# A change to a kernel

A Trainium2 kernel in raw Bass. Each change is traced through the code before it is run; then its result is given, and at the end why.

## The inputs

From the reference program:

~~~python
kernel_name = 'mk_perceiver_d1_seqx_r4_3c84a5'
~~~

The reference program's inputs, by name, type and shape:

~~~text
x: float32 [1, 128, 256]
ctx_1024: float32 [1, 12544, 256]
L0_xattn_Wq: float32 [256, 256]
L0_xattn_bq: float32 [256]
L0_xattn_Wk: float32 [256, 256]
L0_xattn_bk: float32 [256]
L0_xattn_Wv: float32 [256, 256]
L0_xattn_bv: float32 [256]
L0_xattn_Wo: float32 [256, 256]
L0_xattn_bo: float32 [256]
L0_attn_wg_w: float32 [256, 256]
L0_attn_wg_b: float32 [256]
L0_attn_wq_w: float32 [256, 256]
L0_attn_wq_b: float32 [256]
L0_attn_wk_w: float32 [256, 256]
L0_attn_wk_b: float32 [256]
L0_attn_wv_w: float32 [256, 256]
L0_attn_wv_b: float32 [256]
L0_attn_out_w: float32 [256, 256]
L0_attn_out_b: float32 [256]
L0_ffn_attn_norm_w: float32 [256]
L0_ffn_ffn_norm_w: float32 [256]
L0_ffn_wq: float32 [256, 256]
L0_ffn_wk: float32 [256, 256]
L0_ffn_wv: float32 [256, 256]
L0_ffn_wo: float32 [256, 256]
L0_ffn_router_w: float32 [256, 8]
L0_ffn_w1: float32 [8, 256, 512]
L0_ffn_w3: float32 [8, 256, 512]
L0_ffn_w2: float32 [8, 512, 256]
L0_ffn_freqs_cis: float32 [512, 16]
~~~

## The kernel

This version passes the check below. Parts that the changes do not touch are left out, as marked.

~~~python
from contextlib import ExitStack
import concourse.bass as bass
from concourse import mybir
F32 = mybir.dt.float32
F32R = mybir.dt.float32r
I32 = mybir.dt.int32
ALU = mybir.AluOpType
ACT = mybir.ActivationFunctionType
AX_X = mybir.AxisListType.X
P = 128
D = 256
DC = D // P
H = 16
HD = D // H
VW = HD + 1
PAIRS = H // 2
KEYS = 12544
SK = 256
NS = KEYS // SK
BS = 4
NB = NS // BS
LONGEST = NS - (NB - 1) * BS
LAG = BS + 1
LAST = NS - 1 + LAG
RING = 8
VRING = 10
CRING = 4
EARLY = 3
UNITS = 8
GROUPS = 4
GH = H // GROUPS
PROBS = 12
EXPERTS = 8
INNER = 512
IC = INNER // P
SCALE = 0.25
MASKED = -4.0e9
EPS_LN, EPS_RMS, EPS_Z = 1e-5, 1e-6, 1e-6
WEIGHTS = ["xq", "xk", "xv", "xo", "aq", "ak", "av", "ag", "ao", "fq", "fk", "fv", "fo"]
BIASES = ["bxq", "bxv", "bxo", "baq", "bak", "bav", "bag", "bao", "anw", "fnw"]
C_ID, C_BM, C_CA, C_HM, C_LT = 0, 128, 256, 384, 392
C_N = C_LT + EXPERTS * EXPERTS
def block_of(n):
    return min(n // BS, NB - 1)
def first_step(b):
    return b * BS
def last_step(b):
    return NS - 1 if b == NB - 1 else b * BS + BS - 1
COUNTING = [
    "ch_ready",
    "cl_ready",
    "k_done",
    "kh_ready",
    "kl_ready",
    "kt_load0",
    "kt_load1",
    "v_done",
    "k_half",
    "v_half",
    "val_ready",
    "mx_done",
    "mx_read",
    "mparts_ready",
    "bmax_ready",
    "mt_done",
    "mt_read",
    "max_rows",
    "sc_done",
    "exp_ready",
    "pv_done",
    "part_ready",
# ... lines 72 to 74 left out
ONCE = [
# ... lines 76 to 88 left out
LOADS = ["ld_x", "ld_const", "ld_q", "ld_k", "ld_v", "ld_ctx0", "ld_ctx1", "ld_ctx2", "ld_ctx3", "ld_small", "ld_tail",
         "ld_experts0", "ld_experts1", "ld_experts2", "ld_experts3", "experts_loaded", "stored"]
def perceiver_layer(nc, dr, out):
    ctx = ExitStack()
    with ctx:
        def sb(name, shape, dt=F32):
            return ctx.enter_context(nc.sbuf_tensor(name, shape, dt))
        S = {n: ctx.enter_context(nc.semaphore(n)) for n in COUNTING + ONCE + LOADS + ["dve_chain"]}
# ... lines 97 to 102 left out
        ident_r = sb("ident_r", [P, P], F32R)
# ... lines 104 to 111 left out
        stepmax = sb("stepmax", [P, LONGEST, H])
# ... lines 113 to 115 left out
        ARENA = 187 * 1024 - 128
# ... lines 117 to 120 left out
        def place(name, shape, dt=F32):
            size = 4
            for n in shape[1:]:
                size *= n
            h = nc.alloc_sbuf_tensor_at(name, shape, dt, offset=at[0])
            at[0] += (size + 31) // 32 * 32
            assert at[0] <= arena_end, (name, at[0] - arena_end)
            return h
        kT = place("kT", [P, RING, PAIRS, SK], F32R)
        val = place("val", [P, VRING, 2, H, VW])
        qmat = [place(f"qmat{i}", [P, PAIRS, P], F32R) for i in range(2)]
        qM = place("qM", [P, PAIRS, P], F32R)
        probs_start = at[0]
        probs = [place(f"probs{i}", [P, GH, P]) for i in range(PROBS)]
# ... lines 135 to 141 left out
        parts = place("parts", [P, NB, GROUPS * P])
# ... lines 143 to 169 left out
        oT = place("oT", [P, GROUPS, P])
        vaug = place("vaug", [P, H, VW])
        kvr = place("kvr", [P, DC, P + H // DC])
        x1, x2, xl, hres = (place(n, [P, D]) for n in ("x1", "x2", "xl", "hres"))
        fin = place("fin", [P, D])
        share = place("share", [P, EXPERTS, 1])
        tparts = place("tparts", [P, 2, DC, P], F32R)
        B = [ctx.enter_context(nc.psum_tensor(f"bank{i}", [P, 512], F32)) for i in range(2)]
        mx = ctx.enter_context(nc.psum_tensor("maxima", [P, 1024], F32))
        mx_bank = [mx[:, 0:512], mx[:, 512:1024]]
        B = B + mx_bank + [ctx.enter_context(nc.psum_tensor(f"bank{i}", [P, 512], F32)) for i in range(4, 8)]
        k_bank, v_bank, sc_bank, pv_bank = B[0], B[1], B[4:7], B[7]
        turn_bank = [B[1], B[2], B[3], B[0]]
        ident = const[:, C_ID:C_ID + P]
        def bv(first, n=1):
            i = BIASES.index(first)
            return bias[:, i:i + n, :]
        def per_head(v, n):
            return v.unsqueeze(2).broadcast_to([v.shape[0], v.shape[1], n])
        def over_heads(v, n):
            return v.unsqueeze(1).broadcast_to([v.shape[0], n, v.shape[1]])
        block = ctx.enter_context(nc.Block())
        @block.sync
        def _(sp):
            def weight(name):
                return w[name][:, :, :], dr["w_" + name].rearrange("(c p) n -> p c n", p=P)
            def ctx_load(n):
                if n >= CRING:
                    sp.wait_ge(S["cl_ready"], n - CRING + 1)
                sp.dma_start(ctxT[n % CRING][:, :, :], dr["ctxT"][n]).then_inc(S[f"ld_ctx{n % CRING}"], 16)
            def keys_place(n):
                sp.wait_ge(S["kl_ready"], n + 1)
                sp.wait_ge(S["pool_kt"], min(n + 1, RING))
                if n >= RING:
                    sp.wait_ge(S["sc_done"], 8 * (n - RING) + 8)
                for a in range(2 if n else 1):
                    for seg, part in enumerate((0, 1, 0)):
                        row = 64 * a + HD * seg
                        sp.dma_start(kT[row:row + HD, n % RING, :, :].bitcast(F32).rearrange("d (i t) k -> d i (t k)", t=2),
                                     kst[n % 2][64 * a:64 * a + 64, part, :].bitcast(F32)
                                     ).then_inc(S[f"kt_load{n % 2}"], 16)
            def max_rows(b):
                sp.wait_ge(S["mt_read"], b + 1)
                sp.wait_ge(S["pool_qmat"], min(b, 1) + 1)
                if b >= 2:
                    sp.wait_ge(S["sc_done"], 8 * last_step(b - 2) + 8)
                for a in range(2):
                    row = 64 * a + 3 * HD
                    sp.dma_start(qmat[b % 2][row:row + 2, :, :].bitcast(F32),
                                 maxT[2 * PAIRS * a:2 * PAIRS * (a + 1), :].bitcast(F32)
                                 ).then_inc(S["max_rows"], 16)
# ... lines 221 to 227 left out
            biases = bias[:, :, :].rearrange("p n d -> p (n d)")
            sp.dma_start(biases[:, 0:early], dr["biases"][0:early].partition_broadcast(P)).then_inc(S["ld_q"], 16)
            ctx_load(1)
            sp.dma_start(*weight("xv")).then_inc(S["ld_v"], 16)
            for n in range(2, CRING):
                ctx_load(n)
            for t in range(-2, NS + 1):
# ... lines 235 to 241 left out
                if t == LAG:
                    sp.dma_start(biases[:, early:], dr["biases"][early:].partition_broadcast(P)).then_inc(S["ld_small"], 16)
                    sp.dma_start(router[:, :, :], dr["router"].rearrange("(c p) n -> p c n", p=P)).then_inc(S["ld_small"], 16)
                    sp.dma_start(freqs[:, :], dr["freqs"][0:P, :]).then_inc(S["ld_small"], 16)
# ... lines 246 to 268 left out
        def _(pool):
            def context_low(n):
                pool.wait_ge(S["ch_ready"], n + 1)
                pool.tensor_tensor(cparts[n % 2][:, 1, :, :], ctxT[n % CRING][:, :, :],
                                   cparts[n % 2][:, 0, :, :].bitcast(F32), ALU.subtract
                                   ).then_inc(S["cl_ready"], 1)
            def key_ones(r):
                pool.memset(kT[:, r, :, :].bitcast(F32), 1.0).then_inc(S["pool_kt"], 1)
            def queries(b):
                if b == 0:
                    pool.wait_ge(S["dve_q0"], 1)
                    pool.wait_ge(S["act_q0"], 1)
                pool.tensor_copy(qmat[b][:, :, :], qM[:, :, :]).then_inc(S["pool_qmat"], 1)
            pool.memset(qparts[:, :, :, 3, :].bitcast(F32), 0.0)
            pool.memset(maxparts[:, :, :, :].bitcast(F32), 0.0)
            pool.memset(ones[:, :], 1.0)
            pool.memset(val[:, :, :, :, HD:VW], 1.0).then_inc(S["pool_setup"], 1)
            key_ones(0)
            context_low(0)
# ... lines 288 to 303 left out
        def _(act):
            def context_high(n):
                act.wait_ge(S[f"ld_ctx{n % CRING}"], 16 * (n // CRING) + 16)
                if n >= 2:
                    act.wait_ge(S["v_done"], n - 1)
                act.activation(cparts[n % 2][:, 0, :, :], ctxT[n % CRING][:, :, :], ACT.Copy
                               ).then_inc(S["ch_ready"], 1)
            def keys_high(n):
                act.wait_ge(S["k_done"], n + 1)
                if n >= 2:
                    act.wait_ge(S[f"kt_load{n % 2}"], 96 * (n // 2))
                for t in range(2):
                    last = act.activation(kst[n % 2][:, 0, t * SK:(t + 1) * SK], k_bank[:, t * SK:(t + 1) * SK],
                                          ACT.Identity, bias=kbias[:, t:t + 1])
                last.then_inc(S["kh_ready"], 1)
            def values_out(n):
                act.wait_ge(S["v_done"], n + 1)
                if n >= VRING:
                    act.wait_ge(S["pv_done"], 2 * (n - VRING) + 2)
                act.activation(val[:, n % VRING, :, :, 0:HD].rearrange("p j h d -> p (j h) d"),
                               v_bank[:, :].rearrange("p (g d) -> p g d", d=HD), ACT.Copy).then_inc(S["val_ready"], 1)
            def first_keys_half():
                act.wait_ge(S["kl_ready"], 1)
                act.wait_ge(S["pool_kt"], 1)
                for seg, part in enumerate((0, 1, 0)):
                    row = 64 + HD * seg
                    act.dma_start(kT[row:row + HD, 0, :, :].bitcast(F32).rearrange("d (i t) k -> d i (t k)", t=2),
                                  kst[0][64:128, part, :].bitcast(F32)).then_inc(S["kt_load0"], 16)
            def exponential(n, q):
                k = 8 * n + q
                act.wait_ge(S["sc_done"], k + 1)
                if k >= PROBS:
                    act.wait_ge(S["pv_done"], (k - PROBS) // GROUPS + 1)
                act.activation(probs[k % PROBS][:, :, :], sc_bank[k % 3][:, :].rearrange("p (h q) -> p h q", q=P),
                               ACT.Exp).then_inc(S["exp_ready"], 1)
            def max_turned(b):
                act.wait_ge(S["mt_done"], b + 1)
                if b >= 1:
                    act.wait_ge(S["max_rows"], 32 * b)
                act.activation(maxT[:, :], v_bank[0:32, 0:P], ACT.Copy).then_inc(S["mt_read"], 1)
            def part_out(b):
                act.wait_ge(S["pv_done"], 2 * last_step(b) + 2)
                act.activation(parts[:, b, :], pv_bank[:, :], ACT.Copy).then_inc(S["part_ready"], 1)
            act.wait_ge(S["ld_k"], 32)
            act.activation(wk[:, 0, :, :], w["xk"][:, :, :], ACT.Copy).then_inc(S["act_wkvh"], 1)
            context_high(0)
            act.wait_ge(S["ld_const"], 16)
            act.activation(ident_r[:, :], ident, ACT.Copy).then_inc(S["act_ident"], 1)
            keys_high(0)
            context_high(1)
# ... lines 354 to 402 left out
            def highs(e, i):
                for which in range(2):
                    for c in range(DC):
                        last = act.activation(high13[:, i, which, c, :], w13[which][:, e, c, :], ACT.Copy)
                    last.then_inc(S["act_m_high"], 1)
# ... lines 408 to 413 left out
            def sigmoid(e, i):
                act.wait_ge(S["pe_m_h1"], e + 1)
                if not isinstance(e, int) or e >= 2:
                    act.wait_ge(S["dve_m_g"], e - 1)
                act.activation(sig[i], B[i][:, :], ACT.Sigmoid, scale=m_scale[:, :]).then_inc(S["act_m_sig"], 1)
            def gated_out(e, i, loaded=None):
                if loaded is not None:
                    act.wait_ge(S["experts_loaded"], loaded)
                act.wait_ge(S["pe_m_gT"], e + 1)
                if not isinstance(e, int) or e >= 2:
                    act.wait_ge(S["pe_m_down"], e - 1)
                act.activation(gT[i], B[4 + i][:, :], ACT.Copy).then_inc(S["act_m_gT"], 1)
# ... lines 426 to 443 left out
        def _(pe):
            def transpose_d(src, bank, done):
                for c in range(DC):
                    last = pe.transpose(bank[:, c * P:(c + 1) * P], src[:, c * P:(c + 1) * P], ident)
                last.then_inc(S[done], 1)
            def project(srcT, names, bank):
                for i, name in enumerate(names):
                    for c in range(DC):
                        last = pe.matmul(bank[:, i * D:(i + 1) * D], srcT[:, c, :], w[name][:, c, :],
                                         start=(c == 0), stop=(c == DC - 1))
                return last
            products = [(pw, pc, c) for pw, pc in ((0, 0), (1, 0), (0, 1)) for c in range(DC)]
            def keys(n, t, half):
                if (t, half) == (0, 0):
                    if n == 0:
                        pe.wait_ge(S["ch_ready"], 1)
                    elif n < 3:
                        pe.wait_ge(S["cl_ready"], n + 1)
                    if n >= 1:
                        pe.wait_ge(S["kl_ready"], n)
                for i in range(3 * half, 3 * half + 3):
                    pw, pc, c = products[i]
                    if (n, t, i) == (0, 0, 4):
                        pe.wait_ge(S["cl_ready"], 1)
                    last = pe.matmul(k_bank[:, t * SK:(t + 1) * SK], wk[:, pw, c, t * P:(t + 1) * P], cparts[n % 2][:, pc, c, :],
                                     start=(i == 0), stop=(i == 5))
                if (t, half) == (1, 1):
                    last.then_inc(S["k_done"], 1)
            def values(n, j, half):
                if (j, half) == (0, 0) and n >= 1:
                    pe.wait_ge(S["val_ready"], n)
                for i in range(3 * half, 3 * half + 3):
                    pw, pc, c = products[i]
                    last = pe.matmul(v_bank[:, j * D:(j + 1) * D], cparts[n % 2][:, pc, c, j * P:(j + 1) * P], wv[:, pw, c, :],
                                     start=(i == 0), stop=(i == 5))
                if (j, half) == (1, 1):
                    last.then_inc(S["v_done"], 1)
            def keys_placed(n):
                pe.wait_ge(S[f"kt_load{n % 2}"], 96 * (n // 2) + 96)
            top, low = slice(0, 64), slice(64, 128)
            def keys_product(n, swapped, i):
                t, (pw, pc, c) = i // 6, products[i % 6]
                rows, cols = (top, low)[swapped], slice(t * SK, (t + 1) * SK)
                if not swapped and i == 0:
                    pe.wait_ge(S["kl_ready"], n)
                if swapped and i == 0:
                    pe.wait_ge(S["k_half"], n - EARLY + 1)
                if swapped and i == 8:
                    keys_placed(n - 2)
                last = pe.matmul(k_bank[:, cols], wk[rows, pw, c, t * P:(t + 1) * P], cparts[n % 2][rows, pc, c, :],
                                 start=not swapped and i == 0, stop=swapped and i % 6 == 5, skip_group_check=True)
                if i == 11:
                    last.then_inc(S["k_done" if swapped else "k_half"], 1)
            def values_product(n, swapped, i):
                j, (pw, pc, c) = i // 6, products[i % 6]
                rows, cols = (low, top)[swapped], slice(j * D, (j + 1) * D)
                if not swapped and i == 0:
                    turned = [b for b in range(NB - 1) if last_step(b) == n - 4]
                    if turned:
                        pe.wait_ge(S["mt_read"], turned[0] + 1)
                    else:
                        pe.wait_ge(S["val_ready"], n)
                if swapped and i == 0:
                    pe.wait_ge(S["v_half"], n - EARLY + 1)
                last = pe.matmul(v_bank[:, cols], cparts[n % 2][rows, pc, c, j * P:(j + 1) * P], wv[rows, pw, c, :],
                                 start=not swapped and i == 0, stop=swapped and i % 6 == 5, skip_group_check=True)
                if i == 11:
                    last.then_inc(S["v_done" if swapped else "v_half"], 1)
            def project_both(n, swapped, first, end):
                for i in range(first, end):
                    if swapped:
                        values_product(n, True, i)
                        keys_product(n, True, i)
                    else:
                        keys_product(n, False, i)
                        values_product(n, False, i)
            def max_product(n, u, i):
                a, p, unit = u % 2, u // 2 * 2 + i, UNITS * n + u
                if i == 0 and unit >= 2:
                    pe.wait_ge(S["mx_read"], unit - 1)
                rows = (top, low)[a]
                last = pe.matmul(mx_bank[a][:, i * SK:(i + 1) * SK], qM[rows, p, :], kT[rows, n % RING, p, :],
                                 start=True, stop=True)
                if i == 1:
                    last.then_inc(S["mx_done"], 1)
            def maxima(n, u):
                for i in range(2):
                    max_product(n, u, i)
            def maxima_both(n, m):
                if m == 0 and (n == 0 or n + 2 >= NS):
                    keys_placed(n)
                max_product(n, 2 * m, 0)
                max_product(n, 2 * m + 1, 0)
                if m == 0 and n + 3 < NS:
                    pe.wait_ge(S["cl_ready"], n + 4)
                for b in range(NB):
                    if m == 1 and n == first_step(b) + LAG:
                        pe.wait_ge(S["max_rows"], 32 * (b + 1))
                max_product(n, 2 * m, 1)
                max_product(n, 2 * m + 1, 1)
            def fill(n):
                for i in range(n):
                    for rows, bank in ((top, k_bank), (low, v_bank)):
                        pe.matmul(bank[:, 0:SK], ident_r[rows, :], qM[rows, 0:2, :], start=True, stop=True,
                                  skip_group_check=True)
            def turn_max(b):
                pe.wait_ge(S["mparts_ready"], 2 * b + 2)
                if b < NB - 1:
                    pe.wait_ge(S["val_ready"], last_step(b) + 4)
                else:
                    pe.wait_ge(S["kl_ready"], NS)
                bank = v_bank if b < NB - 1 else k_bank
                pe.transpose(bank[:, 0:P].bitcast(F32R), maxparts[:, :, :, :].rearrange("q a s p -> q (a s p)"),
                             ident_r[:, :]).then_inc(S["mt_done"], 1)
            def scores(n, s):
                b, j, half = block_of(n), s // 2, s % 2
                k = 8 * n + 2 * s
                if n == first_step(b) and s == 0 and n + LAG >= NS:
                    pe.wait_ge(S["max_rows"], 32 * (b + 1))
                if k >= 2:
                    pe.wait_ge(S["exp_ready"], k - 1)
                for r in range(GH):
                    p = GH * half + r
                    for a, rows in enumerate((top, low)):
                        last = pe.matmul(sc_bank[(k + a) % 3][:, r * P:(r + 1) * P], kT[rows, n % RING, p, j * P:(j + 1) * P],
                                         qmat[b % 2][rows, p, :], start=True, stop=True)
                        if r == GH - 1:
                            last.then_inc(S["sc_done"], 1)
            def weighted_values(n, j):
                b, ch = block_of(n), 2 * n + j
                first, last_chunk = ch == 2 * first_step(b), ch == 2 * last_step(b) + 1
                if first and b > 0:
                    pe.wait_ge(S["part_ready"], b)
                if ch == 0:
                    pe.wait_ge(S["dve_pvzero"], 1)
                for g in range(GROUPS):
                    pe.wait_ge(S["exp_ready"], GROUPS * ch + g + 1)
                    for r in range(GH):
                        last = pe.matmul(pv_bank[32 * r:32 * r + VW, g * P:(g + 1) * P], val[:, n % VRING, j, GH * g + r, :],
                                         probs[(GROUPS * ch + g) % PROBS][:, r, :], start=(first and g == 0), stop=last_chunk,
                                         skip_group_check=True)
                last.then_inc(S["pv_done"], 1)
            def keep_busy(n):
                for _ in range(n):
                    pe.matmul(B[6][:, 0:P], ident, ident, start=True, stop=True)
            def turn_part(b):
                pe.wait_ge(S["part_ready"], b + 1)
                if b == 0:
                    pe.wait_ge(S["ld_small"], 64)
                    pe.wait_ge(S["val_ready"], NS)
                if b == 1:
                    pe.wait_ge(S["mx_read"], UNITS * NS)
                if b == 3:
                    pe.wait_ge(S["mt_read"], NB)
                if b >= 4:
                    pe.wait_ge(S["dve_partT_read"], b - 3)
                for g in range(GROUPS):
                    last = pe.transpose(turn_bank[b % 4][:, g * P:(g + 1) * P], parts[:, b, g * P:(g + 1) * P], ident)
                last.then_inc(S["pe_partT"], 1)
            def warm_up(n):
                for _ in range(n):
                    pe.matmul(B[6][:, 0:P], warm[:, :], warm[:, :], start=True, stop=True)
            pe.wait_ge(S["dve_warm"], 1)
            warm_up(16)
            pe.wait_ge(S["ld_const"], 16)
            pe.wait_ge(S["dve_xn"], 1)
            transpose_d(xn, B[4], "pe_xnT")
# ... lines 611 to 623 left out
            for i in range(2):
                for p in range(PAIRS // 2):
                    last = pe.transpose(mx_bank[i][:, p * P:(p + 1) * P].bitcast(F32R),
                                        qparts[:, PAIRS // 2 * i + p, :, :, :].rearrange("q a s d -> q (a s d)"),
                                        ident_r[:, :])
                last.then_inc(S["pe_qT"], 1)
            pe.wait_ge(S["dve_wkvl"], 2)
# ... lines 631 to 636 left out
                    keys(2, t, half)
            pe.wait_ge(S["dve_q0"], 1)
            pe.wait_ge(S["act_q0"], 1)
            for j in range(2):
                for half in range(2):
                    values(2, j, half)
            for t in range(LAST + 2):
                n = t - LAG
                if t < LAG:
                    maxima_both(t, 0)
                    maxima(t, 2)
                    maxima(t, 3)
                    for b in range(NB - 1):
                        if t == last_step(b) + 1:
                            turn_max(b)
                    project_both(t + 3, False, 0, 6)
                    maxima(t, 4)
                    project_both(t + 3, False, 6, 12)
                    maxima(t, 5)
                    project_both(t + 3, True, 0, 6)
                    maxima(t, 6)
                    project_both(t + 3, True, 6, 12)
                    maxima(t, 7)
                    continue
                if t < NS:
                    maxima_both(t, 0)
                    if n >= 1:
                        weighted_values(n - 1, 0)
                        weighted_values(n - 1, 1)
                    for b in range(NB - 1):
                        if t == last_step(b) + 1:
                            turn_max(b)
                    maxima_both(t, 1)
                    scores(n, 0)
                    if t + 3 < NS:
                        project_both(t + 3, False, 0, 4)
                        for i in range(2):
                            max_product(t, 4, i)
                            values_product(t + 3, False, 4 + i)
                        scores(n, 1)
                        for i in range(2):
                            keys_product(t + 3, False, 4 + i)
                            max_product(t, 5, i)
                        project_both(t + 3, False, 6, 12)
                        scores(n, 2)
                        for i in range(2):
                            max_product(t, 6, i)
                            keys_product(t + 3, True, i)
                        for i in range(2):
                            values_product(t + 3, True, i)
                            max_product(t, 7, i)
                        project_both(t + 3, True, 2, 6)
                        scores(n, 3)
                        project_both(t + 3, True, 6, 12)
                    else:
                        if t + 3 == NS:
                            pe.wait_ge(S["kl_ready"], NS)
                            pe.wait_ge(S["val_ready"], NS)
                        fill(4)
                        scores(n, 1)
                        fill(2)
                        maxima_both(t, 2)
                        fill(2)
                        scores(n, 2)
                        fill(4)
                        maxima_both(t, 3)
                        scores(n, 3)
                    continue
                if t == NS:
                    turn_part(0)
                    turn_part(1)
                    turn_max(NB - 1)
                    weighted_values(n - 1, 0)
                    weighted_values(n - 1, 1)
                    turn_part(2)
                    turn_part(3)
                if n < NS:
                    scores(n, 0)
                if t > NS:
                    weighted_values(n - 1, 1)
                if n < NS:
                    scores(n, 1)
                    if 4 + 2 * (t - NS) < NB - 1:
                        turn_part(4 + 2 * (t - NS))
                    scores(n, 2)
                    weighted_values(n, 0)
                    scores(n, 3)
                    if 5 + 2 * (t - NS) < NB - 1:
                        turn_part(5 + 2 * (t - NS))
            turn_part(NB - 1)
            keep_busy(8)
            pe.wait_ge(S["dve_att"], 1)
            transpose_d(xn, B[0], "pe_attT")
            keep_busy(3)
            pe.wait_ge(S["dve_attT"], 1)
            pe.wait_ge(S["ld_tail"], 16 * (len(WEIGHTS) - 3))
            project(xnT, ["xo"], B[1]).then_inc(S["pe_xo"], 1)
            keep_busy(6)
# ... lines 735 to 776 left out
            for c in range(DC):
                for u in range(2):
# ... lines 779 to 781 left out
                    pe.matmul(B[4 + 2 * c + u][:, :], xnT[:, c, :], kbd[:, c, GH * u:GH * (u + 1), :],
                              start=True, stop=True).then_inc(S["pe_c_scores"], 1)
            for g in range(GROUPS):
                pe.wait_ge(S["act_c_exp"], g + 1)
# ... lines 786 to 831 left out
            def turn(e, i):
                pe.wait_ge(S["dve_m_g"], e + 1)
                if not isinstance(e, int) or e >= 2:
                    pe.wait_ge(S["act_m_gT"], e - 1)
                for k in range(IC):
                    last = pe.transpose(B[4 + i][:, k * P:(k + 1) * P], sm[:, 8 + 4 * i + k, :], ident)
                last.then_inc(S["pe_m_gT"], 1)
            def down(e, i, first, final):
                pe.wait_ge(S["act_m_gT"], e + 1)
                for k in range(IC):
                    last = pe.matmul(B[6][:, 0:D], pT[:, 4 * i + k, :], w2[:, e, k, :],
                                     start=(first and k == 0), stop=(final and k == IC - 1))
                last.then_inc(S["pe_m_down"], 1)
                if final:
                    return last
# ... lines 847 to 863 left out
        def _(dve):
            links = [0]
            def link(ins):
                links[0] += 1
                ins.then_inc(S["dve_chain"], 1)
                dve.wait_ge(S["dve_chain"], links[0])
            def root_guess(v, y):
                link(dve.tensor_scalar(y.bitcast(I32), v.bitcast(I32), -0.5, float(0x5F3759DF), ALU.mult, ALU.add))
            def root_steps(minus_half_v, y, tmp):
                for _ in range(3):
                    link(dve.tensor_scalar(tmp, y, y, minus_half_v, ALU.mult, ALU.mult))
                    link(dve.tensor_scalar(y, tmp, 1.5, y, ALU.add, ALU.mult))
            def moments(src):
                link(dve.bn_stats(small[:, 0:6], src))
                link(dve.bn_aggr(small[:, 6:8], small[:, 0:6]))
# ... lines 879 to 882 left out
            def variance():
                dve.tensor_scalar(ln_half, var, EPS_LN, -0.5, ALU.add, ALU.mult)
                link(dve.tensor_scalar(ln_var, var, EPS_LN, None, ALU.add))
            def layernorm(dst, src):
                moments(src)
                variance()
                root_guess(ln_var, ln_root)
                root_steps(ln_half, ln_root, ln_tmp)
                return dve.tensor_scalar(dst, src, mean, ln_root, ALU.subtract, ALU.mult)
            def turned(dst, bank, pe_signal, signal):
                dve.wait_ge(S[pe_signal], 1)
                dve.tensor_copy(dst[:, :, :], bank[:, 0:D].rearrange("p (c n) -> p c n", n=P)).then_inc(S[signal], 1)
            def keys_low(n):
                dve.wait_ge(S["kh_ready"], n + 1)
                for t in range(2):
                    cols = slice(t * SK, (t + 1) * SK)
                    last = dve.scalar_tensor_tensor(kst[n % 2][:, 1, cols], k_bank[:, cols], kbias[:, t:t + 1],
                                                    kst[n % 2][:, 0, cols].bitcast(F32), ALU.add, ALU.subtract)
                last.then_inc(S["kl_ready"], 1)
            def step_max(n, u):
                a, m = u % 2, u // 2
                dve.wait_ge(S["mx_done"], UNITS * n + u + 1)
                heads = stepmax[:, n - first_step(block_of(n)), PAIRS * a:PAIRS * (a + 1)]
                dve.tensor_reduce(heads[:, 2 * m:2 * m + 2], mx_bank[a][:, :].rearrange("p (i k) -> p i k", i=2),
                                  AX_X, ALU.max).then_inc(S["mx_read"], 1)
            def block_max(b):
                dve.wait_ge(S["mx_read"], UNITS * last_step(b) + UNITS)
                count = last_step(b) + 1 - first_step(b)
                dve.tensor_reduce(bmax[:, b, :], stepmax[:, 0:count, :].rearrange("p s h -> p h s"), AX_X, ALU.max
                                  ).then_inc(S["bmax_ready"], 1)
                dve.wait_ge(S["bmax_ready"], b + 1)
                if b >= 1:
                    dve.wait_ge(S["mt_done"], b)
                heads = bmax[:, b, :].rearrange("q (a p) -> q a p", a=2)
                none = over_heads(zeros[:, 0:PAIRS], 2)
                dve.scalar_tensor_tensor(maxparts[:, 0:2, 0, :], heads, -1.0, none, ALU.mult, ALU.add
                                         ).then_inc(S["mparts_ready"], 1)
                dve.wait_ge(S["mparts_ready"], 2 * b + 1)
                dve.scalar_tensor_tensor(maxparts[:, 0:2, 1, :], heads, -1.0, maxparts[:, 0:2, 0, :].bitcast(F32),
                                         ALU.mult, ALU.subtract).then_inc(S["mparts_ready"], 1)
            def last_max_turned():
                dve.wait_ge(S["mt_done"], NB)
                dve.wait_ge(S["max_rows"], 32 * (NB - 1))
                dve.tensor_copy(maxT[:, :], k_bank[0:32, 0:P]).then_inc(S["mt_read"], 1)
            dve.memset(warm[:, :], 0.0).then_inc(S["dve_warm"], 1)
            link(dve.memset(zeros[:, :], 0.0))
# ... lines 929 to 951 left out
            dve.wait_ge(S["pe_qT"], 1)
            dve.tensor_copy(qM[:, 0:PAIRS // 2, :], mx_bank[0][:, :].rearrange("p (h q) -> p h q", q=P)
                            ).then_inc(S["dve_q0"], 1)
            keys_low(1)
            for t in range(NS + 1):
                for b in range(NB):
                    if t == last_step(b) + 1:
                        block_max(b)
                if t == NS:
                    last_max_turned()
                if t < NS:
                    for u in range(UNITS):
                        step_max(t, u)
                        if u == 1 and t + 2 < NS:
                            keys_low(t + 2)
            dve.wait_ge(S["ld_small"], 64)
            dve.wait_ge(S["bmax_ready"], NB)
            link(dve.tensor_reduce(small[:, 16:32], bmax[:, :, :].rearrange("p b h -> p h b"), AX_X, ALU.max))
            for a in range(2):
                heads = bweight[:, :, :].rearrange("p b (u a r) -> p b u a r", u=2, a=2)[:, :, :, a, :]
                top = small[:, 16 + PAIRS * a:16 + PAIRS * (a + 1)].rearrange("p (u r) -> p u r", u=2)
                last = dve.tensor_tensor(heads, bmax[:, :, PAIRS * a:PAIRS * (a + 1)].rearrange("p b (u r) -> p b u r", u=2),
                                         top.unsqueeze(1).broadcast_to([P, NB, 2, GH]), ALU.subtract)
            last.then_inc(S["dve_dmax"], 1)
            dve.wait_ge(S["act_bw"], 1)
            merged = merged_t[:, :].rearrange("p (h v) -> p h v", v=VW)
            piece = small[:, 224:224 + H * VW].rearrange("p (h v) -> p h v", v=VW)
            for b in range(NB):
                dve.wait_ge(S["pe_partT"], b + 1)
                bank = turn_bank[b % 4][:, :].rearrange("p (h v) -> p h v", v=P // GH)[:, :, 0:VW]
                ins = dve.tensor_tensor(merged if b == 0 else piece, bank, per_head(bweight[:, b, :], VW), ALU.mult)
                ins.then_inc(S["dve_partT_read"], 1)
                dve.wait_ge(S["dve_partT_read"], b + 1)
                if b:
                    link(dve.tensor_tensor(merged, merged, piece, ALU.add))
            link(dve.reciprocal(small[:, 32:48], merged[:, :, HD]))
            link(dve.tensor_tensor(xn[:, :].rearrange("p (h d) -> p h d", d=HD), merged[:, :, 0:HD],
                                   per_head(small[:, 32:48], HD), ALU.mult))
            dve.tensor_tensor(xn[:, :], xn[:, :], bv("bxv")[:, 0, :], ALU.add).then_inc(S["dve_att"], 1)
# ... lines 991 to 1001 left out
            link(dve.scalar_tensor_tensor(ta[:, :], B[1][:, :], ln_root,
                                          bv("baq", 2).rearrange("p s n -> p (s n)"), ALU.mult, ALU.add))
            dve.tensor_scalar(tc[:, :], ta[:, :], 0.0, None, ALU.min).then_inc(S["dve_a_neg"], 1)
            dve.wait_ge(S["act_a_exp"], 1)
            dve.scalar_tensor_tensor(ta[:, :], ta[:, :], 0.0, tc[:, :], ALU.max, ALU.add).then_inc(S["dve_a_qkv"], 1)
            dve.wait_ge(S["pe_a_proj"], 2)
            dve.scalar_tensor_tensor(tb[:, :], B[2][:, :], ln_root,
# ... lines 1009 to 1073 left out
            def masked(g):
                dve.wait_ge(S["pe_c_scores"], g + 1)
                dve.tensor_tensor(sm[:, GH * g:GH * (g + 1), :], B[4 + g][:, :].rearrange("p (h k) -> p h k", k=P),
                                  over_heads(const[:, C_CA:C_CA + P], GH), ALU.add).then_inc(S["dve_c_masked"], 1)
            def row_max(g):
                dve.wait_ge(S["dve_c_masked"], g + 1)
                dve.tensor_reduce(small[:, 16 + GH * g:16 + GH * (g + 1)], sm[:, GH * g:GH * (g + 1), :], AX_X, ALU.max
                                  ).then_inc(S["dve_c_max"], 1)
            def minus_max(g):
                dve.wait_ge(S["dve_c_max"], g + 1)
                dve.tensor_scalar(small[:, 48 + GH * g:48 + GH * (g + 1)], small[:, 16 + GH * g:16 + GH * (g + 1)],
                                  -SCALE, None, ALU.mult).then_inc(S["dve_c_sub"], 1)
# ... lines 1086 to 1121 left out
            E = EXPERTS
# ... lines 1123 to 1141 left out
            link(dve.tensor_scalar(share[:, :, 0], small[:, 32:40], small[:, 4:5], m_scale[:, :], ALU.mult, ALU.mult))
            def low(e, i, which):
                dve.wait_ge(S["act_m_high"], 2 * e + (which + 1))
                dve.tensor_tensor(low13[which][:, e, :, :], w13[which][:, e, :, :],
                                  high13[:, i, which, :, :].bitcast(F32), ALU.subtract
                                  ).then_inc(S["dve_m_low"], 1)
            def gated(e, i, lows=True):
                sig = sm[:, 4 * i:4 * i + 4, :].rearrange("p a b -> p (a b)")
                g = sm[:, 8 + 4 * i:12 + 4 * i, :].rearrange("p a b -> p (a b)")
# ... lines 1151 to 1171 left out
MATRICES = {"w_xq": ("L0_xattn_Wq", True), "w_xk": ("L0_xattn_Wk", True), "w_xv": ("L0_xattn_Wv", True),
# ... lines 1173 to 1177 left out
VECTORS = {"bxq": "L0_xattn_bq", "bxv": "L0_xattn_bv", "bxo": "L0_xattn_bo",
           "baq": "L0_attn_wq_b", "bak": "L0_attn_wk_b", "bav": "L0_attn_wv_b", "bag": "L0_attn_wg_b",
           "bao": "L0_attn_out_b", "anw": "L0_ffn_attn_norm_w", "fnw": "L0_ffn_ffn_norm_w"}
def constants(np):
    c = np.zeros((P, C_N), np.float32)
    i = np.arange(P)
    c[:, C_ID:C_ID + P] = np.eye(P)
    c[:, C_BM:C_BM + P] = i[:, None] // HD == i[None, :] // HD
    c[:, C_CA:C_CA + P] = np.where(i[:, None] >= i[None, :], 0.0, MASKED)
    c[:, C_HM:C_HM + P // HD] = i[:, None] // HD == np.arange(P // HD)[None, :]
    e = np.arange(EXPERTS)
    c[:, C_LT:C_LT + EXPERTS * EXPERTS] = (e[None, :] < e[:, None]).reshape(1, -1)
    return c
def key_columns(a):
    n = a.ndim - 1
    lead = tuple(range(n))
    parted = a.reshape(a.shape[:-1] + (2, 2, 2, 2, HD))
    return parted.transpose(lead + (n + 3, n + 1, n + 4, n, n + 2)).reshape(a.shape)
def query_columns(a):
    n = a.ndim - 1
    lead = tuple(range(n))
    parted = a.reshape(a.shape[:-1] + (2, 2, GH, HD))
    return parted.transpose(lead + (n, n + 2, n + 1, n + 3)).reshape(a.shape)
def kernel(**inputs):
# ... lines 1202 to 1218 left out
    dr = {n: nc.dram_tensor(f"in_{n}", a.shape, mybir.dt.from_np(a.dtype), kind="ExternalInput").ap()
          for n, a in arrays.items()}
    out = nc.dram_tensor("out", (P, D), F32, kind="ExternalOutput").ap()
# ... lines 1222 to 1225 left out
~~~

## The check

Each version is built for the chip and then run in the instruction-level simulator with its race detector on. The run must end, and the outputs must be finite and agree with the reference within bounds. A version can fail by a data race, a semaphore race, a deadlock, NaN or inf, wrong values, a read of memory that it has not written, or a refusal by the build. The simulator fills memory that was never written with NaN and refuses most reads of bytes that still belong to an earlier tile.

## Change 1, to the kernel above

~~~diff
--- before.py
+++ after.py
@@ -27,6 +27,7 @@
 CRING = 4
 EARLY = 3
 UNITS = 8
+EARLY_UNITS = 4
 GROUPS = 4
 GH = H // GROUPS
 PROBS = 12
@@ -46,6 +47,12 @@
     return b * BS
 def last_step(b):
     return NS - 1 if b == NB - 1 else b * BS + BS - 1
+def units_ahead(n):
+    early = min(n, LAG)
+    return EARLY_UNITS * early + UNITS * (n - early)
+def score_banks(k):
+    late = k >= 8 * (NS - LAG)
+    return [(k + a) % (4 if late else 3) for a in range(2)]
 COUNTING = [
     "ch_ready",
     "cl_ready",
@@ -177,9 +184,12 @@
         B = [ctx.enter_context(nc.psum_tensor(f"bank{i}", [P, 512], F32)) for i in range(2)]
         mx = ctx.enter_context(nc.psum_tensor("maxima", [P, 1024], F32))
         mx_bank = [mx[:, 0:512], mx[:, 512:1024]]
-        B = B + mx_bank + [ctx.enter_context(nc.psum_tensor(f"bank{i}", [P, 512], F32)) for i in range(4, 8)]
+        sc = ctx.enter_context(nc.psum_tensor("scores", [P, 1536], F32))
+        B = B + mx_bank + [sc[:, 512 * i:512 * (i + 1)] for i in range(3)]
+        B = B + [ctx.enter_context(nc.psum_tensor("weighted", [P, 512], F32))]
         k_bank, v_bank, sc_bank, pv_bank = B[0], B[1], B[4:7], B[7]
-        turn_bank = [B[1], B[2], B[3], B[0]]
+        late_bank = sc_bank + [B[0]]
+        turn_bank = [B[1], B[2], B[3]]
         ident = const[:, C_ID:C_ID + P]
         def bv(first, n=1):
             i = BIASES.index(first)
@@ -334,7 +344,7 @@
                 act.wait_ge(S["sc_done"], k + 1)
                 if k >= PROBS:
                     act.wait_ge(S["pv_done"], (k - PROBS) // GROUPS + 1)
-                act.activation(probs[k % PROBS][:, :, :], sc_bank[k % 3][:, :].rearrange("p (h q) -> p h q", q=P),
+                act.activation(probs[k % PROBS][:, :, :], (late_bank if n >= NS - LAG else sc_bank)[score_banks(k - q % 2)[q % 2]][:, :].rearrange("p (h q) -> p h q", q=P),
                                ACT.Exp).then_inc(S["exp_ready"], 1)
             def max_turned(b):
                 act.wait_ge(S["mt_done"], b + 1)
@@ -518,19 +528,41 @@
                         keys_product(n, False, i)
                         values_product(n, False, i)
             def max_product(n, u, i):
-                a, p, unit = u % 2, u // 2 * 2 + i, UNITS * n + u
-                if i == 0 and unit >= 2:
+                a, m, unit = u % 2, u // 2, units_ahead(n) + u
+                p, late = 2 * m + i, n + 3 >= NS
+                if i == 0 and late and m >= 2:
+                    pe.wait_ge(S["mx_read"], unit - 3)
+                elif i == 0 and late and m == 1:
+                    if n + 3 == NS:
+                        pe.wait_ge(S[("kl_ready", "val_ready")[a]], NS)
+                    else:
+                        pe.wait_ge(S["mx_read"], unit - 3)
+                elif i == 0 and late and n + 3 > NS:
+                    pe.wait_ge(S["mx_read"], unit - 3)
+                elif i == 0:
                     pe.wait_ge(S["mx_read"], unit - 1)
                 rows = (top, low)[a]
-                last = pe.matmul(mx_bank[a][:, i * SK:(i + 1) * SK], qM[rows, p, :], kT[rows, n % RING, p, :],
+                bank = (k_bank, v_bank)[a] if late and m % 2 else mx_bank[a]
+                last = pe.matmul(bank[:, i * SK:(i + 1) * SK], qM[rows, p, :], kT[rows, n % RING, p, :],
                                  start=True, stop=True)
                 if i == 1:
                     last.then_inc(S["mx_done"], 1)
-            def maxima(n, u):
+            def early_maxima(n, m):
+                unit = units_ahead(n) + m
+                if m == 0 and n == 0:
+                    keys_placed(0)
+                if unit >= 2:
+                    pe.wait_ge(S["mx_read"], unit - 1)
                 for i in range(2):
-                    max_product(n, u, i)
+                    for a, rows in enumerate((top, low)):
+                        p = 2 * m + i
+                        last = pe.matmul((mx, sc)[m % 2][:, 512 * a + i * SK:512 * a + (i + 1) * SK], qM[rows, p, :],
+                                         kT[rows, n % RING, p, :], start=True, stop=True)
+                    if i == 0 and m == 0:
+                        pe.wait_ge(S["cl_ready"], n + 4)
+                last.then_inc(S["mx_done"], 1)
             def maxima_both(n, m):
-                if m == 0 and (n == 0 or n + 2 >= NS):
+                if m == 0 and n + 2 >= NS:
                     keys_placed(n)
                 max_product(n, 2 * m, 0)
                 max_product(n, 2 * m + 1, 0)
@@ -542,10 +574,8 @@
                 max_product(n, 2 * m, 1)
                 max_product(n, 2 * m + 1, 1)
             def fill(n):
-                for i in range(n):
-                    for rows, bank in ((top, k_bank), (low, v_bank)):
-                        pe.matmul(bank[:, 0:SK], ident_r[rows, :], qM[rows, 0:2, :], start=True, stop=True,
-                                  skip_group_check=True)
+                for _ in range(n):
+                    pe.matmul(sc_bank[2][:, 0:SK], ident_r[top, :], qM[top, 0:2, :], start=True, stop=True)
             def turn_max(b):
                 pe.wait_ge(S["mparts_ready"], 2 * b + 2)
                 if b < NB - 1:
@@ -560,12 +590,18 @@
                 k = 8 * n + 2 * s
                 if n == first_step(b) and s == 0 and n + LAG >= NS:
                     pe.wait_ge(S["max_rows"], 32 * (b + 1))
-                if k >= 2:
+                if k == 0:
+                    pe.wait_ge(S["mx_read"], units_ahead(LAG))
+                elif n < NS - LAG or k == 8 * (NS - LAG) + 2:
                     pe.wait_ge(S["exp_ready"], k - 1)
+                elif k == 8 * (NS - LAG):
+                    pe.wait_ge(S["exp_ready"], k)
+                else:
+                    pe.wait_ge(S["exp_ready"], k - 2)
                 for r in range(GH):
                     p = GH * half + r
                     for a, rows in enumerate((top, low)):
-                        last = pe.matmul(sc_bank[(k + a) % 3][:, r * P:(r + 1) * P], kT[rows, n % RING, p, j * P:(j + 1) * P],
+                        last = pe.matmul((late_bank if n >= NS - LAG else sc_bank)[score_banks(k)[a]][:, r * P:(r + 1) * P], kT[rows, n % RING, p, j * P:(j + 1) * P],
                                          qmat[b % 2][rows, p, :], start=True, stop=True)
                         if r == GH - 1:
                             last.then_inc(S["sc_done"], 1)
@@ -590,15 +626,13 @@
                 pe.wait_ge(S["part_ready"], b + 1)
                 if b == 0:
                     pe.wait_ge(S["ld_small"], 64)
-                    pe.wait_ge(S["val_ready"], NS)
+                    pe.wait_ge(S["mx_read"], units_ahead(NS) - 1)
                 if b == 1:
-                    pe.wait_ge(S["mx_read"], UNITS * NS)
-                if b == 3:
-                    pe.wait_ge(S["mt_read"], NB)
-                if b >= 4:
-                    pe.wait_ge(S["dve_partT_read"], b - 3)
+                    pe.wait_ge(S["mx_read"], units_ahead(NS))
+                if b >= 3:
+                    pe.wait_ge(S["dve_partT_read"], b - 2)
                 for g in range(GROUPS):
-                    last = pe.transpose(turn_bank[b % 4][:, g * P:(g + 1) * P], parts[:, b, g * P:(g + 1) * P], ident)
+                    last = pe.transpose(turn_bank[b % 3][:, g * P:(g + 1) * P], parts[:, b, g * P:(g + 1) * P], ident)
                 last.then_inc(S["pe_partT"], 1)
             def warm_up(n):
                 for _ in range(n):
@@ -643,32 +677,32 @@
             for t in range(LAST + 2):
                 n = t - LAG
                 if t < LAG:
-                    maxima_both(t, 0)
-                    maxima(t, 2)
-                    maxima(t, 3)
+                    early_maxima(t, 0)
+                    early_maxima(t, 1)
                     for b in range(NB - 1):
                         if t == last_step(b) + 1:
                             turn_max(b)
+                    fill(12)
                     project_both(t + 3, False, 0, 6)
-                    maxima(t, 4)
+                    early_maxima(t, 2)
                     project_both(t + 3, False, 6, 12)
-                    maxima(t, 5)
-                    project_both(t + 3, True, 0, 6)
-                    maxima(t, 6)
-                    project_both(t + 3, True, 6, 12)
-                    maxima(t, 7)
+                    project_both(t + 3, True, 0, 4)
+                    early_maxima(t, 3)
+                    project_both(t + 3, True, 4, 12)
                     continue
                 if t < NS:
                     maxima_both(t, 0)
+                    if t + 3 >= NS:
+                        maxima_both(t, 1)
                     if n >= 1:
                         weighted_values(n - 1, 0)
                         weighted_values(n - 1, 1)
                     for b in range(NB - 1):
                         if t == last_step(b) + 1:
                             turn_max(b)
-                    maxima_both(t, 1)
-                    scores(n, 0)
                     if t + 3 < NS:
+                        maxima_both(t, 1)
+                        scores(n, 0)
                         project_both(t + 3, False, 0, 4)
                         for i in range(2):
                             max_product(t, 4, i)
@@ -689,17 +723,11 @@
                         scores(n, 3)
                         project_both(t + 3, True, 6, 12)
                     else:
-                        if t + 3 == NS:
-                            pe.wait_ge(S["kl_ready"], NS)
-                            pe.wait_ge(S["val_ready"], NS)
-                        fill(4)
+                        scores(n, 0)
+                        maxima_both(t, 2)
                         scores(n, 1)
-                        fill(2)
-                        maxima_both(t, 2)
-                        fill(2)
+                        maxima_both(t, 3)
                         scores(n, 2)
-                        fill(4)
-                        maxima_both(t, 3)
                         scores(n, 3)
                     continue
                 if t == NS:
@@ -712,17 +740,16 @@
                     turn_part(3)
                 if n < NS:
                     scores(n, 0)
+                    scores(n, 1)
                 if t > NS:
+                    weighted_values(n - 1, 0)
                     weighted_values(n - 1, 1)
                 if n < NS:
-                    scores(n, 1)
-                    if 4 + 2 * (t - NS) < NB - 1:
-                        turn_part(4 + 2 * (t - NS))
+                    for b in range(4 + 2 * (t - NS), 6 + 2 * (t - NS)):
+                        if b < NB - 1:
+                            turn_part(b)
                     scores(n, 2)
-                    weighted_values(n, 0)
                     scores(n, 3)
-                    if 5 + 2 * (t - NS) < NB - 1:
-                        turn_part(5 + 2 * (t - NS))
             turn_part(NB - 1)
             keep_busy(8)
             pe.wait_ge(S["dve_att"], 1)
@@ -899,14 +926,20 @@
                     last = dve.scalar_tensor_tensor(kst[n % 2][:, 1, cols], k_bank[:, cols], kbias[:, t:t + 1],
                                                     kst[n % 2][:, 0, cols].bitcast(F32), ALU.add, ALU.subtract)
                 last.then_inc(S["kl_ready"], 1)
+            def early_max(n, m):
+                dve.wait_ge(S["mx_done"], units_ahead(n) + m + 1)
+                heads = stepmax[:, n - first_step(block_of(n)), :].rearrange("q (a p) -> q a p", a=2)
+                both = (mx, sc)[m % 2][:, 0:1024].rearrange("p (a i k) -> p a i k", a=2, i=2)
+                dve.tensor_reduce(heads[:, :, 2 * m:2 * m + 2], both, AX_X, ALU.max).then_inc(S["mx_read"], 1)
             def step_max(n, u):
                 a, m = u % 2, u // 2
-                dve.wait_ge(S["mx_done"], UNITS * n + u + 1)
+                dve.wait_ge(S["mx_done"], units_ahead(n) + u + 1)
                 heads = stepmax[:, n - first_step(block_of(n)), PAIRS * a:PAIRS * (a + 1)]
-                dve.tensor_reduce(heads[:, 2 * m:2 * m + 2], mx_bank[a][:, :].rearrange("p (i k) -> p i k", i=2),
+                bank = (k_bank, v_bank)[a] if n + 3 >= NS and m % 2 else mx_bank[a]
+                dve.tensor_reduce(heads[:, 2 * m:2 * m + 2], bank[:, :].rearrange("p (i k) -> p i k", i=2),
                                   AX_X, ALU.max).then_inc(S["mx_read"], 1)
             def block_max(b):
-                dve.wait_ge(S["mx_read"], UNITS * last_step(b) + UNITS)
+                dve.wait_ge(S["mx_read"], units_ahead(last_step(b) + 1))
                 count = last_step(b) + 1 - first_step(b)
                 dve.tensor_reduce(bmax[:, b, :], stepmax[:, 0:count, :].rearrange("p s h -> p h s"), AX_X, ALU.max
                                   ).then_inc(S["bmax_ready"], 1)
@@ -959,7 +992,12 @@
                         block_max(b)
                 if t == NS:
                     last_max_turned()
-                if t < NS:
+                if t < LAG:
+                    early_max(t, 0)
+                    keys_low(t + 2)
+                    for m in range(1, EARLY_UNITS):
+                        early_max(t, m)
+                elif t < NS:
                     for u in range(UNITS):
                         step_max(t, u)
                         if u == 1 and t + 2 < NS:
@@ -978,7 +1016,7 @@
             piece = small[:, 224:224 + H * VW].rearrange("p (h v) -> p h v", v=VW)
             for b in range(NB):
                 dve.wait_ge(S["pe_partT"], b + 1)
-                bank = turn_bank[b % 4][:, :].rearrange("p (h v) -> p h v", v=P // GH)[:, :, 0:VW]
+                bank = turn_bank[b % 3][:, :].rearrange("p (h v) -> p h v", v=P // GH)[:, :, 0:VW]
                 ins = dve.tensor_tensor(merged if b == 0 else piece, bank, per_head(bweight[:, b, :], VW), ALU.mult)
                 ins.then_inc(S["dve_partT_read"], 1)
                 dve.wait_ge(S["dve_partT_read"], b + 1)
~~~

### Trace

1. The diff in order.
- `EARLY_UNITS`, `units_ahead`, `score_banks`: unit counts for `mx_done`/`mx_read`, and a score bank ring of 3 or, late, 4.
- PSUM: banks 4-6 become one tensor `scores`, bank 7 becomes `weighted`; `late_bank` adds B[0]; `turn_bank` shrinks to B[1], B[2], B[3].
- `exponential`: new bank index.
- `max_product`: late odd m goes to k_bank/v_bank, with new waits. `early_maxima`: mx and sc pairs.
- `fill`: now sc_bank[2], top rows only.
- `scores`: new waits and banks.
- `turn_part`: new waits, modulo 3.
- PE loop: early steps, steps 46-48 and the tail are reordered.
- DVE: `early_max`, `step_max`, `block_max`, the main loop, and the `turn_bank` index.

2. Constants: NS = 49, NB = 12, LAG = 5, NS-LAG = 44. `units_ahead(5)` = 20, `units_ahead(48)` = 364, `units_ahead(49)` = 372. PSUM use is 1+1+2+3+1 = 8 banks, which fits. `B[4:7]` are now slices of `sc`, indexed again just as `mx_bank` slices are.

3. Early units. Does a pair get rewritten before it is read? Unit 4n+m uses mx for even m and sc for odd m, and waits for `mx_read` >= unit-1, which is the read of unit-2, the last one on that pair. Unit 2 waits for 1 and unit 19 waits for 18. The top and low row tiles write different banks. The reduce reads [P,2,2,256] across two banks and writes [P,2,2] into `heads`; the Trainium skill allows a multi-bank PSUM read, and PSUM as a single source is legal on VectorE. `mx_done` rises on the last matmul, and matmuls complete in order.

4. The early loop's lost waits. `keys_placed(0)` is kept; `keys_placed(t+1)` comes from `keys_product(t+3, True, 8)`. `cl_ready` >= n+4 sits in `early_maxima(n,0)` before `project_both(t+3)`. At t = 4 `turn_max(0)` needs `block_max(0)`, which needs `mx_read` 16. Units 16 and 17 wait for 15 and 16, so no cycle forms.

5. Transition at t = 5. Unit 20 takes mx_bank[0] and waits for 19, covering unit 18 on mx. `scores(0,0)` waits for `mx_read` 20, which covers unit 19 on sc. `fill(12)` puts nothing that is read into sc_bank[2]. The lines between the query projection and `dve_q0` are partly left out; the wait on qM precedes the first `early_maxima` write to sc.

6. Score banks. Middle trip k = 2: banks 2 and 0, wait `exp_ready` 1, which is exp 0. For k = 350 the banks are 2 and 0. Late, k = 352 takes banks 0 and 1 and waits for 352, so every earlier exponential is done. k = 354 takes 2 and 3 and waits for 353; the last user of bank 2 was exp 350. k = 356 takes 0 and 1 and waits for 354, covering 352 and 353. k = 358 waits for 356. ACT computes `score_banks(k - q % 2)[q % 2]`, the same index. Bank 3 is k_bank: could `last_max_turned` still be reading it? `scores(44,0)` waits for `max_rows` 384, and those DMAs are issued only after `mt_read` 12, so it is free.

7. Late maxima. n = 46, m = 0: unit-1 covers the preceding u = 6, 7 in mx. m = 1: k_bank waits for `kl_ready` 49 and v_bank for `val_ready` 49. m >= 2 waits for unit-3, the read of unit-4, the same bank. n = 47 and 48: unit-3 for all. In each of these a read of unit x is proved by `mx_read` >= x+1.
The wait for `val_ready` 49 now stands before `scores(41,0)`. Could ACT place `values_out(48)` behind an exponential that needs those scores? ACT's loop is left out, but `turn_max` at t = 8 waits for `val_ready` 11 before `scores(3,0)`, an equivalent position, so the existing order appears to supply it.

8. `turn_part(0)` at t = 49. It transposes into `turn_bank[0]` = B[1] = v_bank. Who used v_bank last? In `max_product(48, 7, i)`: a = 1, m = 3, late, so `bank = (k_bank, v_bank)[a]` is v_bank and unit = 364+7 = 371. DVE reads it in `step_max(48, 7)` over all 512 columns, and that read raises `mx_read` from 371 to 372.
The new wait is `pe.wait_ge(S["mx_read"], units_ahead(NS) - 1)`, that is 371. It is met by the read of unit 370, which is u = 6 on k_bank. Unit 371 may still be being reduced.

9. Does another line order that read before the transpose? `part_ready` >= 1 comes from ACT copying pv_bank for block 0, long past. `ld_small` comes from DMA. `scores(43,2)` and `scores(43,3)`, issued after unit 371's matmuls, wait only on `exp_ready`. Nothing ACT does for those is shown to depend on `mx_read` 372. `turn_part(1)` waits for 372, but after the transposes of `turn_part(0)` have been issued; `turn_max(11)` waits on `mparts_ready` 24, later still. The removed `val_ready` wait covered only ACT's reads. So TensorE writes columns 0-511 of v_bank while VectorE may be reading them: the same bytes, the same bank and all quadrants, unordered. By the Trainium skill's PSUM page, a TensorE write against a VectorE access to one bank and quadrant is also a collision.

10. The other `turn_part` waits. b = 1 on B[2]: last unit 368, wait 372. b = 2 on B[3]: covered by the same wait. b = 3 returns to B[1] and waits for `dve_partT_read` 1; b = 4 waits for 2, each covering b-3.
`turn_part(3)` now needs DVE's first merge, hence `act_bw`, before `scores(44,0)`. Formerly `turn_part(4)` needed it after `scores(44,1)`. ACT's place for `act_bw` is in left-out lines, so a cycle there can be neither shown nor excluded.

11. Tail order. `exponential(44,7)`, k = 359, needs `pv_done` 87, and weighted step 43 gives 88. k = 363 needs 88. k = 364 needs 89, given by `weighted_values(44,0)`, which now precedes `scores(45,2)`. No cycle shows. The final `weighted_values(48, ...)` runs at t = 54, before `turn_part(11)`.

12. Weighing. The one fault proven on printed lines is the count at `turn_part(0)`, one short of unit 371's read of v_bank. The scores of step 43 may give DVE time in practice, but no semaphore orders the pair, which is what a race detector looks for. The possible `act_bw` cycle rests on unseen lines and ranks below. The forecast is a data race on B[1] at t = 49.

Verdict before the run: it fails with a data race (chance of passing: 12 in 100).

### Result

The version failed with a data race.

~~~text
PsumBankConflict: PSUM bank conflict (core 0): PE WRITE(bank1) and the earlier DVE READ(bank1) both use PSUM bank 1, partitions 0-31, and nothing orders them: the earlier instruction is DVE instruction #526 and engine PE is only synchronized with DVE instructions through #525.
Prior Instruction I-11851 : DVE TensorReduce wait:S[mx_done]>=372 out=[dt.float32@stepmax_set+78:[[80, 128], [1, 2]]] in=[dt.float32@bank1_set:[[512, 128], [256, 2], [1, 256]]] op=AluOpType.max axis=AxisListType.X  update:S[mx_read]++1
Current Instruction I-9939 :  PE Matmult wait:S[mx_read]>=371 out=[dt.float32@bank1_set:[[512, 128], [1, 128]]] in=[dt.float32@const_set:[[456, 128], [1, 128]], dt.float32@parts_76_set:[[6144, 128], [1, 128]]] start_tensor_calc=True stop_tensor_calc=True is_transpose=True tile_size=(128, 128) tile_position=(0, 0) 
~~~

## Trying a fix

Steps 8 and 9 found this fault. DVE #526 is `step_max(48, 7)`, waiting for `mx_done` 372 and reading bank1; the PE transpose is `turn_part(0)`, waiting for `mx_read` 371. That count covers DVE only through #525, unit 370 on `k_bank`. The other printed bank waits recount correctly.

~~~diff
--- before.py
+++ after.py
@@ -627,5 +627,5 @@
                 if b == 0:
                     pe.wait_ge(S["ld_small"], 64)
-                    pe.wait_ge(S["mx_read"], units_ahead(NS) - 1)
+                    pe.wait_ge(S["mx_read"], units_ahead(NS))
                 if b == 1:
                     pe.wait_ge(S["mx_read"], units_ahead(NS))
~~~

Waiting for 372 includes the increment of unit 371's reduce, so the transpose into B[1] follows the last read of that bank. The matmuls of unit 371 are issued before it and DVE needs nothing later from PE for that read, so the wait adds no cycle. The remaining risk is hidden behind the first fault: `turn_part(3)` needs a merge and `act_bw` before `scores(44, 0)`, and ACT's place for it is left out. Chance of passing: 75 in 100.

The patched version passed the check.

The pass confirms that the count at `turn_part(0)` was the only fault the check finds in this version; the patched version was not run on a chip. The patch cures the fault, and all of change 1's bank moves stay. It gives up only the overlap of the first transposes with DVE's reduce of unit 371. The wait for `units_ahead(NS)` at b == 1 now repeats a count PE has already seen and could go.

## Why change 1 failed

The deciding rule is the Trainium skill's PSUM page: engines must be semaphore-guarded by bank and quadrant, and a TensorE write meeting a VectorE access raises `PSUM_COLLISION` and can spoil the read. A chip would be harmed whenever the two overlap in time (not run).

Before the change no `max_product` output entered B[1] (only `turn_max` put turned block maxima there, which ACT copied out), and the `val_ready` wait in `turn_part(0)` covered ACT's last copy out of it.

The trace in hindsight. The forecast of the trace was right; steps 8 and 9 decided it, and they hold. Step 5 leaned partly on left-out projection lines. Step 7 inferred ACT's order from `turn_max` at t = 8. Step 10 left open a cycle through `act_bw`. The patched version keeps the `val_ready` 49 wait, the `dve_partT_read` wait for b >= 3 and the place of `turn_part(3)`, so its pass settles these doubts for the simulator.

To carry over. When a change moves results into another PSUM bank, recount for each later writer of that bank the last unit read there: a wait on `mx_read` proves the read of unit x only from a count of x + 1 up, and a lower count needs some other ordering.
